# A change to a kernel

A Trainium2 kernel in raw Bass for eight cores. Each change is traced through the code before it is run; then its result is given, and at the end why.

## The inputs

From the reference program:

~~~python
kernel_name = 'mk_xattn_seq_d2_seqx_r8_c4b142'
~~~

The reference program's inputs, by name, type and shape, before any split over the cores:

~~~text
x: float32 [16, 256, 128]
ctx_768: float32 [16, 64, 96]
L0_xattn_pre_w1: float32 [96, 128]
L0_xattn_pre_w2: float32 [128, 128]
L0_xattn_norm_w: float32 [4, 128]
L0_xattn_in_proj_w: float32 [4, 512, 128]
L0_xattn_conv_w: float32 [4, 256, 4]
L0_xattn_conv_b: float32 [4, 256]
L0_xattn_x_proj_w: float32 [4, 40, 256]
L0_xattn_dt_proj_w: float32 [4, 256, 8]
L0_xattn_dt_proj_b: float32 [4, 256]
L0_xattn_A_log: float32 [4, 256, 16]
L0_xattn_D_param: float32 [4, 256]
L0_xattn_out_proj_w: float32 [4, 128, 256]
L0_xattn_final_norm_w: float32 [128]
L1_xattn_Wq1: float32 [128, 1024]
L1_xattn_Wk1: float32 [128, 1024]
L1_xattn_Wv1: float32 [128, 1024]
L1_xattn_Wo1: float32 [1024, 128]
L1_xattn_bo1: float32 [128]
L1_xattn_Wq2: float32 [128, 1024]
L1_xattn_Wk2: float32 [96, 1024]
L1_xattn_Wv2: float32 [96, 1024]
L1_xattn_Wo2: float32 [1024, 128]
L1_xattn_bo2: float32 [128]
L1_xattn_Wp: float32 [128, 1024]
L1_xattn_bp: float32 [1024]
L1_xattn_Wf: float32 [512, 128]
L1_xattn_bf: float32 [128]
L1_xattn_g1: float32 [128]
L1_xattn_b1: float32 [128]
L1_xattn_g2: float32 [128]
L1_xattn_b2: float32 [128]
L1_xattn_g3: float32 [128]
L1_xattn_b3: float32 [128]
~~~

## The kernel

This version passes the check below. Parts that the changes do not touch are left out, as marked.

~~~python
import concourse.bass as bass
from concourse import mybir
from contextlib import ExitStack
fp32 = mybir.dt.float32
bf16 = mybir.dt.bfloat16
ALU = mybir.AluOpType
ACT = mybir.ActivationFunctionType
AX = mybir.AxisListType
CORES = 8
P = 128
B = 16 // CORES
S = 256
SC = 64
T = S + SC
CD = 96
L = 4
DI = 256
NH = DI // P
NS = 16
DC = 4
DR = 8
EPS = 1e-5
BANK = 512
SIZES = [3, 3, 3, 3, 3, 1]
NG = len(SIZES)
PIECES = [(h, sum(SIZES[:g]), n) for h in range(NH) for g, n in enumerate(SIZES)]
NP = len(PIECES)
STEPS = L * B
RING = 6
HRING = 8
AHEAD = 4
C_SLOTS = {9: (0, 1), 10: (2, 3), 11: (4, 5)}
C_OUT = {8: (0, 1), 9: (2, 3), 10: (4, 5)}
SUM_SLOTS = {1: (0,), 2: (1,), 5: (2,), 6: (3,), 7: (4, 5), 8: (6,), 9: (7,), 10: (8,), 11: (9,)}
BC = 2 * NS
XPW = 3 * BC + DR
DTROW = 3 * BC
U_RMS, U_XI, U_Z, U_XP, U_DT, U_C = 0, 1, (3, 4), 5, 6, 8
NU = U_C + NG
CH_NORM, CH_BIAS, CH_D, NCH = 0, 1, 1 + NH, 1 + 2 * NH
def mamba_phase(nc, H, X, XN, vec, eye, ones, ctxT, dram):
    ctx = ExitStack()
    with ctx:
        def sb(name, shape, dt=fp32):
            return ctx.enter_context(nc.sbuf_tensor(name, shape, dt))
        def sem(name):
            return ctx.enter_context(nc.semaphore(name))
# ... lines 48 to 58 left out
        A = sb("A", [P, L * NH * NS])
# ... lines 60 to 63 left out
        F = sb("F", [P, T])
# ... lines 65 to 74 left out
        psB = [ctx.enter_context(nc.psum_tensor(f"psB{i}", [P, 2 * BANK], fp32)) for i in range(2)]
        psY = [ctx.enter_context(nc.psum_tensor(f"psY{i}", [P, BANK], fp32)) for i in range(NH)]
        psPP = ctx.enter_context(nc.psum_tensor("psP", [P, 2 * BANK], fp32))
# ... lines 78 to 95 left out
        def first_needed(U):
            return SC if U // B == L - 1 else 0
        def seq(U):
            return H[:, U % B, :]
# ... lines 100 to 108 left out
            def weights(l):
                for dst, src in ((ip[:, l], dram["ip"][l]), (cw[:, l], dram["cw"](l))):
                    sp.dma_start(dst, src).then_inc(front_in[l], 16)
                for dst, src in ((Wxp[:, l], dram["xp"][l]), (Wdt[DTROW:DTROW + DR + 1, l], dram["dtw"][l]),
                                 (Wop[:, l], dram["op"][l])):
                    sp.dma_start(dst, src).then_inc(proj_in[l], 16)
# ... lines 115 to 127 left out
            def normalise(f):
                pool.wait_ge(rstd_ready, f + 1)
                nc.gpsimd.tensor_tensor(xn[:, DC - 1:], seq(f), rs[:], ALU.mult).then_inc(xn_ready, 1)
            def times_u(f, h):
                pool.wait_ge(proj_evac, f * NU + U_DT + h + 1)
                nc.gpsimd.tensor_tensor(dtu[:, f % 2, h], dt[:, f % 2, h], u[:, f % 2, h],
                                        ALU.mult).then_inc(dtu_ready, 1)
            def gate(U, h):
                t0 = first_needed(U)
                pool.wait_ge(y_done, U * NH + h + 1)
                nc.gpsimd.tensor_tensor(yg[:, h, t0:], yg[:, h, t0:], sz[:, U % 2, h, t0:],
                                        ALU.mult).then_inc(g_ready, 1)
            def times_c(U, i):
                h, n0, n = PIECES[i]
                t0 = first_needed(U)
                if h == 0:
                    pool.wait_ge(proj_evac, U * NU + U_C + i + 1)
                pool.wait_ge(scan_done, U * NP + i + 1)
                nc.gpsimd.tensor_tensor(hs[:, (U * NP + i) % HRING, 0:n, t0:], hs[:, (U * NP + i) % HRING, 0:n, t0:],
                                        Cb[:, U % 2, n0:n0 + n, t0:], ALU.mult).then_inc(z_done, 1)
# ... lines 148 to 167 left out
        def _(act):
# ... lines 169 to 171 left out
            nc.scalar.activation(H[:, :, 0:SC], psP[1][:, 0:B * SC].rearrange("p (b t) -> p b t", t=SC),
                                 ACT.Copy).then_inc(pre_act, 1)
            nc.scalar.preload_act_table_set("natural_log_exp_and_others")
            act.wait_ge(consts_set, 1)
            act.wait_ge(small_in, 16 * 3)
            nc.scalar.activation(A[:], al[:], ACT.Exp).then_inc(a_exp, 1)
            act.wait_ge(a_exp, 1)
            nc.scalar.activation(A[:], A[:], ACT.Copy, scale=-1.0).then_inc(a_ready, 1)
            def evac(f, q, out, func=ACT.Identity, t0=0, **kw):
                act.wait_ge(proj_done, f * NU + q + 1)
                nc.scalar.activation(out, psP[q % 2][:out.shape[0], t0:T], func, **kw).then_inc(proj_evac, 1)
            def square(f):
                if f < B:
                    act.wait_ge(x_in, 16)
                    act.wait_ge(pre_act, 2)
                else:
                    act.wait_ge(h_updated, f - B + 1)
                nc.scalar.activation(sq[:], seq(f), ACT.Square).then_inc(sq_ready, 1)
            def rstd(f):
                evac(f, U_RMS, rs[:], ACT.Ln, scale=1.0 / P, bias=eps[:])
                act.wait_ge(proj_evac, f * NU + U_RMS + 1)
                nc.scalar.activation(rs[:], rs[:], ACT.Exp, scale=-0.5).then_inc(rstd_ready, 1)
            def front_out(f):
                par, l, t0 = f % 2, f // B, first_needed(f)
                def z_out(h):
                    evac(f, U_Z[h], sz[:, par, h, t0:], ACT.Silu, t0)
# ... lines 198 to 207 left out
                act.wait_ge(proj_evac, f * NU + U_XP + 1)
                nc.scalar.activation(part[:, par, :], F[0:3 * BC, :], ACT.Copy).then_inc(part_written, 1)
                for h in range(NH):
                    dt_out(f, h)
                next_part(f, 0)
                nc.scalar.preload_act_table_set("natural_log_exp_and_others")
            def next_part(f, j):
                rows = BC * (2 - j)
                act.wait_ge(res_ready, f * 2 + j + 1)
                nc.scalar.activation(part[0:rows, f % 2, :], res[0:rows, :], ACT.Copy).then_inc(part_written, 1)
            def dt_out(f, h):
                if f >= 2:
                    act.wait_ge(dtu_ready, (f - 1) * NH)
                    act.wait_ge(dA_ready, (f - 1) * NP)
                evac(f, U_DT + h, dt[:, f % 2, h], ACT.Softplus)
            def c_out(f, g):
                t0 = first_needed(f)
                n0, n = sum(SIZES[:g]), SIZES[g]
                act.wait_ge(proj_done, f * NU + U_C + g + 1)
                nc.scalar.activation(Cb[:, f % 2, n0:n0 + n, t0:],
                                     psPP[:, 0:n * (T - t0)].rearrange("p (n t) -> p n t", t=T - t0),
                                     ACT.Copy).then_inc(proj_evac, 1)
            def decay(U, i):
                h, n0, n = PIECES[i]
                l = U // B
                if U * NP + i >= RING:
                    act.wait_ge(scan_done, U * NP + i - RING + 1)
                if n0 == 0:
                    act.wait_ge(proj_evac, U * NU + U_DT + h + 1)
                for m in range(n):
                    a = (l * NH + h) * NS + n0 + m
                    last = nc.scalar.activation(dA[:, i % RING, m, 1:T], dt[:, U % 2, h, 1:T], ACT.Exp,
                                                scale=A[:, a:a + 1])
                last.then_inc(dA_ready, 1)
# ... lines 242 to 267 left out
            def fin_deviation(j):
                act.wait_ge(fin_sum, (1, 3)[j])
                nc.scalar.activation(frs, fsum, ACT.Ln, bias=eps[:], scale=1.0 / P).then_inc(fin_ln, 1)
                act.wait_ge(fin_ln, j + 1)
                nc.scalar.activation(frs, frs, ACT.Exp, scale=-0.5).then_inc(fin_rs, 1)
            act.wait_ge(h_updated, STEPS - 1)
            nc.scalar.activation(fsq, H[:, fb, SC:T], ACT.Square).then_inc(fin_sq, 1)
# ... lines 275 to 283 left out
            def fold(l):
                dve.wait_ge(front_in[l], 16 * 2)
                norm = ch[:, l, CH_NORM:CH_NORM + 1]
                nc.vector.scalar_tensor_tensor(cw[:, l], ip[:, l, 0:DI].unsqueeze(1).broadcast_to([P, DC, DI]), norm,
                                               cw[:, l], ALU.mult, ALU.mult)
                nc.vector.tensor_scalar(ip[:, l, DI:2 * DI], ip[:, l, DI:2 * DI], norm, None, ALU.mult).then_inc(folded, 1)
            def remainder(f, j):
                rows = BC * (2 - j)
                dve.wait_ge(part_written, f * 3 + j + 1)
                nc.vector.tensor_tensor(res[0:rows, :], (F if j == 0 else res)[0:rows, :], part[0:rows, f % 2, :],
                                        ALU.subtract).then_inc(res_ready, 1)
            def skip(U, h):
                t0, l = first_needed(U), U // B
                dve.wait_ge(reduce_done, U * NP + (h + 1) * NG)
                nc.vector.scalar_tensor_tensor(yg[:, h, t0:], u[:, U % 2, h, t0:], ch[:, l, CH_D + h:CH_D + h + 1],
                                               psY[h][:, t0:T], ALU.mult, ALU.add).then_inc(y_done, 1)
            def residual(U):
                t0 = first_needed(U)
                dve.wait_ge(out_done, U + 1)
                nc.vector.tensor_tensor(seq(U)[:, t0:], seq(U)[:, t0:], psP[0][:, t0:T],
                                        ALU.add).then_inc(h_updated, 1)
            def drive(U, i):
                h, n0, n = PIECES[i]
                if n0 == 0:
                    dve.wait_ge(dtu_ready, U * NH + h + 1)
                dve.wait_ge(B_ready, U * NP + i + 1)
                bank = psB[i % 2][:, 0:n * T].rearrange("p (n t) -> p n t", t=T)
                nc.vector.tensor_tensor(bank, bank, dtu[:, U % 2, h:h + 1, :].broadcast_to([P, n, T]),
                                        ALU.mult).then_inc(dbu_done, 1)
            def scan(U, i):
                h, n0, n = PIECES[i]
                dve.wait_ge(dbu_done, U * NP + i + 1)
                dve.wait_ge(dA_ready, U * NP + i + 1)
                if U * NP + i >= HRING:
                    dve.wait_ge(reduce_done, U * NP + i - HRING + 1)
                nc.vector.tensor_tensor_scan(hs[:, (U * NP + i) % HRING, 0:n].rearrange("p n t -> p (n t)"),
                                             dA[:, i % RING, 0:n].rearrange("p n t -> p (n t)"),
                                             psB[i % 2][:, 0:n * T], 0.0, ALU.mult, ALU.add).then_inc(scan_done, 1)
            def fin_norm():
                dve.wait_ge(later_in, 16 * len(dram["later"]))
                dve.wait_ge(fin_rs, 1)
                nc.vector.scalar_tensor_tensor(X[:, fb], H[:, fb, SC:T], vec[:, V_FN:V_FN + 1], frs, ALU.mult,
                                               ALU.mult).then_inc(fin_x, 1)
            def fin_centre():
                dve.wait_ge(fin_sum, 2)
                nc.vector.scalar_tensor_tensor(fxc, fsum, -1.0 / P, X[:, fb], ALU.mult, ALU.add).then_inc(fin_xc, 1)
            def fin_scale():
                dve.wait_ge(fin_rs, 2)
                nc.vector.scalar_tensor_tensor(fxc, fxc, vec[:, V_G:V_G + 1], frs, ALU.mult,
                                               ALU.mult).then_inc(fin_scaled, 1)
                dve.wait_ge(fin_scaled, 1)
                nc.vector.tensor_scalar(XN[:, fb], fxc, vec[:, V_B:V_B + 1], None, ALU.add)
# ... lines 336 to 365 left out
        def _(pe):
            pe.wait_ge(pre_in, 16 * 3)
            nc.tensor.matmul(psP[0][:, 0:B * SC], w1[:], ctxT[:], start=True, stop=True).then_inc(pre_mm, 1)
            pe.wait_ge(pre_act, 1)
            nc.tensor.matmul(psP[1][:, 0:B * SC], w2[:], pre[:], start=True, stop=True).then_inc(pre_mm, 1)
            pe.wait_ge(pre_act, 2)
            pe.wait_ge(consts_set, 1)
            pe.wait_ge(zero_set, 1)
            pe.wait_ge(small_in, 16 * 3)
            def use(f, q):
                if f * NU + q >= 2:
                    pe.wait_ge(proj_evac, f * NU + max(q - 1, 0))
                return psP[q % 2]
            def rms(f):
                bank = use(f, U_RMS)
                pe.wait_ge(sq_ready, f + 1)
                nc.tensor.matmul(bank[:, 0:T], ones[:], sq[:], start=True, stop=True).then_inc(proj_done, 1)
            def in_x(f, h):
                bank = use(f, U_XI + h)
                pe.wait_ge(xn_ready, f + 1)
                pe.wait_ge(folded, f // B + 1)
                for t in range(DC):
                    last = nc.tensor.matmul(bank[:, 0:T], cw[:, f // B, t, h * P:(h + 1) * P], xn[:, t:t + T],
                                            start=(t == 0), stop=(t == DC - 1))
                last.then_inc(proj_done, 1)
            def in_z(f, h):
                t0 = first_needed(f)
                bank = use(f, U_Z[h])
                nc.tensor.matmul(bank[:, t0:T], ip[:, f // B, DI + h * P:DI + (h + 1) * P], xn[:, DC - 1 + t0:],
                                 start=True, stop=True).then_inc(proj_done, 1)
            def x_proj(f):
                bank = use(f, U_XP)
                pe.wait_ge(proj_evac, f * NU + U_XI + NH)
                pe.wait_ge(proj_in[f // B], 16 * 3)
                for h in range(NH):
                    last = nc.tensor.matmul(bank[0:XPW, 0:T], Wxp[:, f // B, h, :], u[:, f % 2, h, :],
                                            start=(h == 0), stop=(h == NH - 1))
                last.then_inc(proj_done, 1)
            def dt_proj(f, h):
                bank = use(f, U_DT + h)
                pe.wait_ge(proj_evac, f * NU + U_XP + 1)
                rows = slice(DTROW, DTROW + DR + 1)
                nc.tensor.matmul(bank[:, 0:T], Wdt[rows, f // B, h * P:(h + 1) * P], F[rows, :],
                                 start=True, stop=True).then_inc(proj_done, 1)
            def bcast(banks, rows, par, t0=0):
                W = T - t0
                for m, row in enumerate(rows):
                    lo = m * W
                    while lo < (m + 1) * W:
                        hi = min((m + 1) * W, (lo // BANK + 1) * BANK)
                        last = nc.tensor.matmul(banks[:, lo:hi], sel[:, row, :],
                                                part[:, par, t0 + lo - m * W:t0 + hi - m * W], start=True, stop=True)
                        lo = hi
                return last
            def c_bcast(f, g):
                n0 = NS + sum(SIZES[:g])
                pe.wait_ge(proj_evac, f * NU + U_C + g)
                pe.wait_ge(part_written, f * 3 + 3)
                bcast(psPP, range(n0, n0 + SIZES[g]), f % 2, first_needed(f)).then_inc(proj_done, 1)
            def b_bcast(U, i):
                h, n0, n = PIECES[i]
                if U * NP + i >= 2:
                    pe.wait_ge(scan_done, U * NP + i - 1)
                if i == 0:
                    pe.wait_ge(part_written, U * 3 + 3)
                bcast(psB[i % 2], range(n0, n0 + n), U % 2).then_inc(B_ready, 1)
            def reduce(U, i):
                h, n0, n = PIECES[i]
                t0 = first_needed(U)
                if n0 == 0 and U > 0:
                    pe.wait_ge(y_done, (U - 1) * NH + h + 1)
                pe.wait_ge(z_done, U * NP + i + 1)
                for m in range(n):
                    last = nc.tensor.matmul(psY[h][:, t0:T], eye[:], hs[:, (U * NP + i) % HRING, m, t0:],
                                            start=(n0 + m == 0), stop=(n0 + m == NS - 1))
                last.then_inc(reduce_done, 1)
            def out_proj(U, h):
                t0 = first_needed(U)
                if h == 0:
                    pe.wait_ge(proj_evac, min(U + 2, STEPS) * NU)
                    if U == STEPS - 1:
                        pe.wait_ge(h_updated, U)
                pe.wait_ge(g_ready, U * NH + h + 1)
                last = nc.tensor.matmul(psP[0][:, t0:T], Wop[:, U // B, h, :], yg[:, h, t0:],
                                        start=(h == 0), stop=(h == NH - 1))
                if h == NH - 1:
                    last.then_inc(out_done, 1)
            def fin_sums(j):
                if j == 0:
                    pe.wait_ge(proj_evac, STEPS * NU)
                if j == 1:
                    pe.wait_ge(fin_x, 1)
                else:
                    pe.wait_ge(fin_sq, 1 + j // 2)
                nc.tensor.matmul(fsum, ones[:], X[:, fb] if j == 1 else fsq, start=True, stop=True).then_inc(fin_sum, 1)
            rms(0)
            in_x(0, 0)
# ... lines 463 to 514 left out
HEADS = 16
DH = 64
INNER = HEADS * DH
PAIRS = HEADS // 2
QT = S // P
FFI = 4 * P
FC = FFI // P
TOK = B * S
QSCALE = DH ** -0.5
V_FN, V_G, V_B, V_BO, V_BF, V_BP, NVEC = 0, 1, 4, 7, 9, 10, 18
NQKV = 12
RINGP = 4
HALF = PAIRS // 2
CG = 2 * QT
def attention_phase(nc, H, X, XN, eye, ones, ctxT, vec, wq, wk, wv, wo, load, ca, ff, out):
    ctx = ExitStack()
    with ctx:
        def sb(name, shape):
            return ctx.enter_context(nc.sbuf_tensor(name, shape, fp32))
        def sem(name):
            return ctx.enter_context(nc.semaphore("at_" + name))
        def bank(name):
            return ctx.enter_context(nc.psum_tensor("at_" + name, [P, BANK], fp32))
# ... lines 538 to 541 left out
        xc, xsq, rs = sb("xc", [P, B, S]), sb("xsq", [P, B, S]), sb("at_rs", [P, B, S])
        q, k = sb("q", [P, 2, PAIRS, S]), sb("k", [P, 2, PAIRS, S])
        v = sb("v", [P, 2, QT, INNER])
        nmax = sb("nmax", [P, HEADS, QT])
        rsum, rinv = sb("rsum", [P, QT, HEADS]), sb("rinv", [P, QT, HEADS])
        pr, prT = sb("pr", [P, RINGP, QT, S]), sb("prT", [P, RINGP, QT, S])
        oT = sb("oT", [P, 2, PAIRS, S])
        kT, vT = sb("kT", [P, PAIRS, B * SC]), sb("vT", [P, PAIRS, B * SC])
        G = sb("G", [P, B, PAIRS, 2, SC])
        VW = sb("VW", [P, B, PAIRS, P])
        cmax = sb("cmax", [P, CG, HEADS // 2])
        csum, cinv = sb("csum", [P, CG, HEADS // 2]), sb("cinv", [P, CG, HEADS // 2])
        cp = sb("cp", [P, CG, HEADS // 2, SC])
        cpT = sb("cpT", [P, 2, HALF, S])
        gl, m = sb("gl", [P, B, FC, S]), sb("m", [P, B, FC, S])
        y = sb("y", [P, B, S])
        bS, bT, bO = ([bank(f"{n}{i}") for i in range(2)] for n in "STO")
        bR, bW = bank("R"), bank("W")
        ca_in, ff_in, stored = sem("ca_in"), sem("ff_in"), sem("stored")
        eps_set, h_sq, h_sum, h_ln, h_rs, x_ready = (sem(n) for n in ("eps_set", "h_sq", "h_sum", "h_ln", "h_rs",
                                                                     "x_ready"))
        mean_sum, xc_ready, sq_ready, var_sum = (sem(n) for n in ("mean_sum", "xc_ready", "sq_ready", "var_sum"))
        ln_done, rs_ready, scaled, xn_ready = (sem(n) for n in ("ln_done", "rs_ready", "scaled", "xn_ready"))
        proj_done, q_evac, kv_evac = sem("proj_done"), sem("q_evac"), sem("kv_evac")
        s_done, max_done, exp_done = sem("s_done"), sem("max_done"), sem("exp_done")
        rinv_done, norm_done = sem("rinv_done"), sem("norm_done")
        t_done, t_evac, av_done, o_evac = sem("t_done"), sem("t_evac"), sem("av_done"), sem("o_evac")
        wo_done, wo_evac = sem("wo_done"), sem("wo_evac")
        ctx_done, ctx_act, ctx_dve = sem("ctx_done"), sem("ctx_act"), sem("ctx_dve")
# ... lines 571 to 576 left out
        NJ = B * PAIRS
        NH2 = B * HEADS
        NC = B * CG
        def ln(which, b):
            return which * B + b - 1
        def cunit(n):
            return n // CG, n % CG // QT, n % QT
        def gate_bank(b, two):
            return bO[two] if b == 0 else (bR, bW)[two]
        @block.sync
        def _(sp):
            for dst, src in load[0]:
                sp.dma_start(dst, src).then_inc(ca_in, 16)
            for dst, src in load[1]:
                sp.dma_start(dst, src).then_inc(ff_in, 16)
            for b in range(B):
                sp.wait_ge(y_done, b + 1)
                sp.dma_start(out[:, b * S:(b + 1) * S], y[:, b]).then_inc(stored, 16)
            sp.wait_ge(ca_in, 16 * len(load[0]))
            sp.wait_ge(ff_in, 16 * len(load[1]))
            sp.wait_ge(stored, 16 * B)
# ... lines 598 to 601 left out
            def normalise(h):
                pool.wait_ge(rinv_done, h + 1)
                r = h % RINGP
                nc.gpsimd.tensor_tensor(pr[:, r], pr[:, r], rinv[:, :, h % HEADS:h % HEADS + 1].broadcast_to([P, QT, S]),
                                        ALU.mult).then_inc(norm_done, 1)
            def cnormalise(n):
                pool.wait_ge(cinv_done, n + 1)
                t = cp[:, n % CG]
                nc.gpsimd.tensor_tensor(t, t, cinv[:, n % CG, :].unsqueeze(2).broadcast_to([P, HEADS // 2, SC]),
                                        ALU.mult).then_inc(cnorm_done, 1)
# ... lines 612 to 616 left out
        def _(pe):
            def rms():
                pe.wait_ge(h_sq, 1)
                nc.tensor.matmul(bS[1][:, 0:S], ones[:], hsq[:], start=True, stop=True).then_inc(h_sum, 1)
            def mean(which, b):
                if which == 0:
                    pe.wait_ge(x_ready, b)
                    dst = bT[b]
                else:
                    pe.wait_ge(wo_evac if which == 1 else co_evac, b + 1)
                    dst = bR
                nc.tensor.matmul(dst[:, 0:S], ones[:], X[:, b], start=True, stop=True).then_inc(mean_sum, 1)
            def variance(which, b):
                pe.wait_ge(sq_ready, ln(which, b) + 1)
                dst = bO[b] if which == 0 else bR
                nc.tensor.matmul(dst[:, 0:S], ones[:], xsq[:, b], start=True, stop=True).then_inc(var_sum, 1)
            def proj_bank(b, n):
                return bW if b == 0 and n % 2 else bR
            def project(b, n):
                left = n - 1 if b == 0 else n
                if left >= 5:
                    pe.wait_ge(kv_evac, b * 8 + left - 4)
                elif left >= 1:
                    pe.wait_ge(q_evac, b * 4 + left)
                elif b > 0:
                    pe.wait_ge(kv_evac, b * 8)
                dst = proj_bank(b, n)
                if n == 0 and b > 0:
                    pe.wait_ge(xn_ready, ln(0, b) + 1)
                if n < 8:
                    w = (wq, wk)[n // 4]
                    for i in range(2):
                        c = (n % 4 * 2 + i) * P
                        last = nc.tensor.matmul(dst[:, i * S:(i + 1) * S], w[:, c:c + P], XN[:, b], start=True, stop=True)
                else:
                    t, half = (n - 8) // 2, n % 2
                    last = nc.tensor.matmul(dst[:], XN[:, b, t * P:(t + 1) * P], wv[:, half * BANK:(half + 1) * BANK],
                                            start=True, stop=True)
                last.then_inc(proj_done, 1)
            def scores(h):
                b, p2, lo = h // HEADS, h % HEADS // 2, h % 2 * DH
                if h >= 2:
                    pe.wait_ge(exp_done, h - 1)
                if h % HEADS == 0:
                    pe.wait_ge(q_evac, b * 4 + 4)
                    pe.wait_ge(kv_evac, b * 8 + 8)
                for t in range(QT):
                    last = nc.tensor.matmul(bS[h % 2][:, t * S:(t + 1) * S], q[lo:lo + DH, b % 2, p2, t * P:(t + 1) * P],
                                            k[lo:lo + DH, b % 2, p2, :], start=True, stop=True)
                last.then_inc(s_done, 1)
            def transposes(h):
                if h >= 2:
                    pe.wait_ge(t_evac, h - 1)
                pe.wait_ge(norm_done, h + 1)
                for kt in range(QT):
                    for t in range(QT):
                        last = nc.tensor.transpose(bT[h % 2][:, kt * S + t * P:kt * S + (t + 1) * P],
                                                   pr[:, h % RINGP, t, kt * P:(kt + 1) * P], eye[:])
                last.then_inc(t_done, 1)
            def attend(J):
                b, p2 = J // PAIRS, J % PAIRS
                if J >= 2:
                    pe.wait_ge(o_evac, J - 1)
                pe.wait_ge(t_evac, 2 * J + 2)
                for kt in range(QT):
                    for e in range(2):
                        h = 2 * p2 + e
                        last = nc.tensor.matmul(bO[J % 2][e * DH:(e + 1) * DH, 0:S], v[:, b % 2, kt, h * DH:(h + 1) * DH],
                                                prT[:, h % RINGP, kt, :], start=(kt == 0), stop=(kt == QT - 1))
                last.then_inc(av_done, 1)
            def output(b):
                pe.wait_ge(o_evac, (b + 1) * PAIRS)
                for p2 in range(PAIRS):
                    last = nc.tensor.matmul(bW[:, 0:S], wo[:, p2, :], oT[:, b % 2, p2, :],
                                            start=(p2 == 0), stop=(p2 == PAIRS - 1))
                last.then_inc(wo_done, 1)
            def context_kv(w, part, dst):
                for i in range(HALF):
                    c = (part * HALF + i) * P
                    last = nc.tensor.matmul(dst[:, i * B * SC:(i + 1) * B * SC], w[:, c:c + P], ctxT[:],
                                            start=True, stop=True)
                last.then_inc(ctx_done, 1)
            def context_g(part):
                for i in range(HALF):
                    for e, dst in enumerate((bR, bW)):
                        lo, p2 = e * DH, part * HALF + i
                        last = nc.tensor.matmul(dst[:, i * B * SC:(i + 1) * B * SC], wq2[lo:lo + DH, p2, :],
                                                kT[lo:lo + DH, p2, :], start=True, stop=True)
                last.then_inc(ctx_done, 1)
            def context_vw(r):
                b, part = r // 2, r % 2
                if r == 0:
                    pe.wait_ge(o_evac, NJ)
                    pe.wait_ge(ctx_dve, 2)
                else:
# ... lines 712 to 719 left out
            def cscores(n):
                b, part, t = cunit(n)
                if n < 2:
                    pe.wait_ge(exp_done, NH2)
                else:
                    pe.wait_ge(csub_done, n - 1)
                if n % CG == 0:
                    pe.wait_ge(xn_ready, ln(1, b) + 1)
                    pe.wait_ge(ctx_act, 6)
                nc.tensor.matmul(bS[n % 2][:], XN[:, b, t * P:(t + 1) * P],
                                 G[:, b, part * HALF:(part + 1) * HALF].rearrange("p a e s -> p (a e s)"),
                                 start=True, stop=True).then_inc(cs_done, 1)
            def ctransposes(n):
                if n < 2:
                    pe.wait_ge(t_evac, NH2)
                else:
                    pe.wait_ge(ct_evac, n - 1)
                pe.wait_ge(cnorm_done, n + 1)
                for i in range(HALF):
                    last = nc.tensor.transpose(bT[n % 2][:, i * P:(i + 1) * P],
                                               cp[:, n % CG, 2 * i:2 * i + 2, :].rearrange("p e s -> p (e s)"), eye[:])
                last.then_inc(ct_done, 1)
            def coutput(b, part):
                pe.wait_ge(ct_evac, b * CG + part * QT + QT)
                pe.wait_ge(ctx_act, 6 + 2 * b + part + 1)
                pe.wait_ge(ctx_dve, 2 + 2 * b + part + 1)
# ... lines 746 to 754 left out
            def chunks(b, two, dst, first):
                for e in range(2):
                    lo = first + (2 * two + e) * P
                    last = nc.tensor.matmul(dst[:, e * S:(e + 1) * S], wp[:, lo:lo + P], XN[:, b], start=True, stop=True)
                return last
            def gate(b, two):
                if two == 0:
                    pe.wait_ge(xn_ready, ln(2, b) + 1)
                    if b == 0:
                        pe.wait_ge(ctx_act, 10)
                        pe.wait_ge(ctx_dve, 6)
                elif b > 0:
                    pe.wait_ge(co_evac, B)
                chunks(b, two, gate_bank(b, two), FFI).then_inc(g_done, 1)
            def value(b, two):
                if b == 0:
                    pe.wait_ge(csub_done, NC)
                else:
                    pe.wait_ge(m_done, (b - 1) * FC + 2 * two + 2)
                chunks(b, two, bS[two], 0).then_inc(a_done, 1)
            def feed(b):
                if b == 0:
                    pe.wait_ge(ct_evac, NC)
                for c in range(FC):
                    pe.wait_ge(m_done, b * FC + c + 1)
                    last = nc.tensor.matmul(bT[b][:, 0:S], wf[:, c, :], m[:, b, c, :], start=(c == 0), stop=(c == FC - 1))
                last.then_inc(f_done, 1)
            for n in range(NQKV):
                project(0, n)
                if n == 1:
                    rms()
                if n == 4:
                    mean(0, 1)
                if n == 6:
                    variance(0, 1)
            scores(0)
            scores(1)
            for h in range(NH2):
                if h < NQKV:
                    project(1, h)
                if h + 2 < NH2:
                    scores(h + 2)
                if h >= 4 and h % 2 == 0:
                    attend(h // 2 - 2)
                if h >= 1:
                    transposes(h - 1)
                if h == HEADS:
                    pe.wait_ge(ca_in, 16 * len(load[0]))
                    context_kv(wk2, 0, bR)
                    context_kv(wk2, 1, bW)
                if h == HEADS + 2:
                    pe.wait_ge(ctx_act, 1)
                    context_kv(wv2, 0, bR)
                    pe.wait_ge(ctx_act, 2)
                    context_kv(wv2, 1, bW)
# ... lines 810 to 813 left out
                    mean(1, 0)
                if h == HEADS + 9:
                    variance(1, 0)
                if h == HEADS + 11:
                    pe.wait_ge(ln_done, ln(1, 0) + 1)
                    context_g(0)
                if h == HEADS + 13:
                    pe.wait_ge(ctx_act, 4)
                    context_g(1)
            attend(NJ - 2)
            transposes(NH2 - 1)
            cscores(0)
            cscores(1)
            attend(NJ - 1)
            cscores(2)
            pe.wait_ge(ctx_act, 6)
            output(1)
            cscores(3)
            context_vw(0)
            mean(1, 1)
# ... lines 834 to 869 left out
        def _(act):
            act.wait_ge(eps_set, 1)
            def rsqrt_mean(i, r, src, summed, logged, ready):
                act.wait_ge(summed, i + 1)
                nc.scalar.activation(r, src[:, 0:S], ACT.Ln, bias=eps[:], scale=1.0 / P).then_inc(logged, 1)
                act.wait_ge(logged, i + 1)
                nc.scalar.activation(r, r, ACT.Exp, scale=-0.5).then_inc(ready, 1)
            def square(which, b):
                act.wait_ge(xc_ready, ln(which, b) + 1)
                nc.scalar.activation(xsq[:, b], xc[:, b], ACT.Square).then_inc(sq_ready, 1)
            def deviation(which, b):
                rsqrt_mean(ln(which, b), rs[:, b], bO[b] if which == 0 else bR, var_sum, ln_done, rs_ready)
            def q_out(b, n):
                act.wait_ge(proj_done, b * NQKV + n + 1)
                src = bW if b == 0 and n % 2 else bR
                nc.scalar.activation(q[:, b % 2, 2 * n:2 * n + 2, :].rearrange("p a s -> p (a s)"), src[:],
                                     ACT.Copy, scale=QSCALE).then_inc(q_evac, 1)
            def probabilities(h):
                act.wait_ge(max_done, h + 1)
                if h >= RINGP:
                    act.wait_ge(t_done, h - RINGP + 1)
                for t in range(QT):
                    last = nc.scalar.activation(pr[:, h % RINGP, t, :], bS[h % 2][:, t * S:(t + 1) * S], ACT.Exp,
                                                bias=nmax[:, h % HEADS, t:t + 1],
                                                accum_out=rsum[:, t, h % HEADS:h % HEADS + 1])
                last.then_inc(exp_done, 1)
            def heads_out(J):
                act.wait_ge(av_done, J + 1)
                nc.scalar.activation(oT[:, J // PAIRS % 2, J % PAIRS, :], bO[J % 2][:, 0:S], ACT.Copy).then_inc(o_evac, 1)
            def keys_out(part):
                act.wait_ge(ctx_done, part + 1)
                nc.scalar.activation(kT[:, part * HALF:(part + 1) * HALF].rearrange("p a s -> p (a s)"),
                                     (bR, bW)[part][:], ACT.Copy, scale=QSCALE).then_inc(ctx_act, 1)
            def g_out(part):
                act.wait_ge(ctx_done, 5 + part)
                for e, src in enumerate((bR, bW)):
                    nc.scalar.activation(G[:, :, part * HALF:(part + 1) * HALF, e, :].rearrange("p b a s -> p a b s"),
                                         src[:].rearrange("p (a b s) -> p a b s", b=B, s=SC), ACT.Copy).then_inc(ctx_act, 1)
            def vw_out(r):
                act.wait_ge(ctx_done, 7 + r)
                nc.scalar.activation(VW[0:DH, r // 2, r % 2 * HALF:(r % 2 + 1) * HALF, :].rearrange("p a d -> p (a d)"),
                                     bO[0][0:DH, :], ACT.Copy).then_inc(ctx_act, 1)
            def cexponentials(n):
                act.wait_ge(csub_done, n + 1)
                t = cp[:, n % CG].rearrange("p h s -> p (h s)")
                nc.scalar.activation(t, t, ACT.Exp).then_inc(cexp_done, 1)
            def cprobs_out(n):
                b, part, t = cunit(n)
                act.wait_ge(ct_done, n + 1)
                if 2 * b + part >= 2:
                    act.wait_ge(co_half, 2 * b + part - 1)
                nc.scalar.activation(cpT[:, (2 * b + part) % 2, :, t * P:(t + 1) * P],
                                     bT[n % 2][:].rearrange("p (a s) -> p a s", s=P), ACT.Copy).then_inc(ct_evac, 1)
            def gelu(b):
                for c in range(FC):
                    act.wait_ge(g_done, b * FC // 2 + c // 2 + 1)
                    nc.scalar.activation(gl[:, b, c, :], gate_bank(b, c // 2)[:, c % 2 * S:(c % 2 + 1) * S], ACT.Gelu,
                                         bias=vec[:, V_BP + FC + c:V_BP + FC + c + 1]).then_inc(gelu_done, 1)
            q_out(0, 0)
            q_out(0, 1)
            rsqrt_mean(0, hrs[:], bS[1], h_sum, h_ln, h_rs)
            q_out(0, 2)
            q_out(0, 3)
            square(0, 1)
            deviation(0, 1)
            for h in range(NH2):
                probabilities(h)
                if h < 4:
                    q_out(1, h)
                if h >= 5 and h % 2 == 1:
                    heads_out((h - 5) // 2)
                if h == HEADS:
                    keys_out(0)
                    keys_out(1)
                if h == HEADS + 8:
                    square(1, 0)
                if h == HEADS + 10:
                    deviation(1, 0)
                if h == HEADS + 12:
                    g_out(0)
                if h == HEADS + 14:
                    g_out(1)
            heads_out(NJ - 2)
            heads_out(NJ - 1)
            cexponentials(0)
            cexponentials(1)
# ... lines 956 to 982 left out
        def _(dve):
            def rmsnorm(b):
                dve.wait_ge(h_rs, b)
                nc.vector.scalar_tensor_tensor(X[:, b], H[:, b, SC:T], vec[:, V_FN:V_FN + 1], hrs[:],
                                               ALU.mult, ALU.mult).then_inc(x_ready, 1)
            def centre(which, b):
                dve.wait_ge(mean_sum, ln(which, b) + 1)
                src = bT[b] if which == 0 else bR
                nc.vector.scalar_tensor_tensor(xc[:, b], src[:, 0:S], -1.0 / P, X[:, b],
                                               ALU.mult, ALU.add).then_inc(xc_ready, 1)
            def scale_shift(which, b):
                i = ln(which, b)
                dve.wait_ge(rs_ready, i + 1)
                nc.vector.scalar_tensor_tensor(xc[:, b], xc[:, b], vec[:, V_G + which:V_G + which + 1], rs[:, b],
                                               ALU.mult, ALU.mult).then_inc(scaled, 1)
                dve.wait_ge(scaled, i + 1)
                nc.vector.tensor_scalar(XN[:, b], xc[:, b], vec[:, V_B + which:V_B + which + 1], None,
                                        ALU.add).then_inc(xn_ready, 1)
            def kv_out(b, n):
                dve.wait_ge(proj_done, b * NQKV + 4 + n + 1)
                if n < 4:
                    dst = k[:, b % 2, 2 * n:2 * n + 2, :].rearrange("p a s -> p (a s)")
                else:
                    dst = v[:, b % 2, (n - 4) // 2, n % 2 * BANK:(n % 2 + 1) * BANK]
                src = bW if b == 0 and n % 2 else bR
                nc.vector.tensor_copy(dst, src[:]).then_inc(kv_evac, 1)
            def maximum(h):
                dve.wait_ge(s_done, h + 1)
                nc.vector.tensor_reduce(nmax[:, h % HEADS, :], bS[h % 2][:].rearrange("p (t s) -> p t s", s=S), axis=AX.X,
                                        op=ALU.max, negate=True).then_inc(max_done, 1)
            def inverse(h):
                dve.wait_ge(exp_done, h + 1)
                c = slice(h % HEADS, h % HEADS + 1)
                nc.vector.reciprocal(rinv[:, :, c], rsum[:, :, c]).then_inc(rinv_done, 1)
            def probs_out(h):
                dve.wait_ge(t_done, h + 1)
                if h >= RINGP:
                    dve.wait_ge(av_done, h // 2 - 1)
                nc.vector.tensor_copy(prT[:, h % RINGP].rearrange("p a s -> p (a s)"), bT[h % 2][:]).then_inc(t_evac, 1)
            def residual(b, done, count, bias, added):
                dve.wait_ge(done, count)
                nc.vector.scalar_tensor_tensor(X[:, b], bW[:, 0:S], vec[:, bias:bias + 1], X[:, b],
                                               ALU.add, ALU.add).then_inc(added, 1)
            def values_out(part):
                dve.wait_ge(ctx_done, 3 + part)
                nc.vector.tensor_copy(vT[:, part * HALF:(part + 1) * HALF].rearrange("p a s -> p (a s)"),
                                      (bR, bW)[part][:]).then_inc(ctx_dve, 1)
            def vw_out(r):
                dve.wait_ge(ctx_done, 7 + r)
                nc.vector.tensor_copy(VW[DH:P, r // 2, r % 2 * HALF:(r % 2 + 1) * HALF, :].rearrange("p a d -> p (a d)"),
                                      bO[1][DH:P, :]).then_inc(ctx_dve, 1)
            def subtract_max(n):
                s = bS[n % 2][:].rearrange("p (h s) -> p h s", s=SC)
                dve.wait_ge(cs_done, n + 1)
                nc.vector.tensor_reduce(cmax[:, n % CG, :], s, axis=AX.X, op=ALU.max).then_inc(cmax_done, 1)
                dve.wait_ge(cmax_done, n + 1)
                if n >= CG:
                    dve.wait_ge(ct_done, n - CG + 1)
                nc.vector.tensor_tensor(cp[:, n % CG], s, cmax[:, n % CG, :].unsqueeze(2).broadcast_to([P, HEADS // 2, SC]),
                                        ALU.subtract).then_inc(csub_done, 1)
            def sums(n):
                dve.wait_ge(cexp_done, n + 1)
                nc.vector.tensor_reduce(csum[:, n % CG, :], cp[:, n % CG], axis=AX.X, op=ALU.add).then_inc(csum_done, 1)
                dve.wait_ge(csum_done, n + 1)
                nc.vector.reciprocal(cinv[:, n % CG, :], csum[:, n % CG, :]).then_inc(cinv_done, 1)
            def gated(b):
                for c in range(FC):
                    dve.wait_ge(a_done, b * FC // 2 + c // 2 + 1)
                    dve.wait_ge(gelu_done, b * FC + c + 1)
                    nc.vector.scalar_tensor_tensor(m[:, b, c, :], bS[c // 2][:, c % 2 * S:(c % 2 + 1) * S],
                                                   vec[:, V_BP + c:V_BP + c + 1], gl[:, b, c, :],
                                                   ALU.add, ALU.mult).then_inc(m_done, 1)
            def finish(b):
                dve.wait_ge(f_done, b + 1)
                nc.vector.scalar_tensor_tensor(y[:, b], bT[b][:, 0:S], vec[:, V_BF:V_BF + 1], X[:, b],
                                               ALU.add, ALU.add).then_inc(y_done, 1)
            rmsnorm(1)
            for n in range(8):
                kv_out(0, n)
                if n == 0:
                    centre(0, 1)
                if n == 3:
                    scale_shift(0, 1)
            maximum(0)
            for h in range(NH2):
                if h + 1 < NH2:
                    maximum(h + 1)
                if 4 <= h < NQKV:
                    kv_out(1, h - 4)
                if h >= 2:
                    probs_out(h - 2)
                inverse(h)
                if h == HEADS + 3:
                    values_out(0)
                    values_out(1)
                if h == HEADS + 5:
                    residual(0, wo_done, 1, V_BO, wo_evac)
                if h == HEADS + 8:
                    centre(1, 0)
                if h == HEADS + 11:
                    scale_shift(1, 0)
            probs_out(NH2 - 2)
            probs_out(NH2 - 1)
            subtract_max(0)
            subtract_max(1)
            sums(0)
            subtract_max(2)
            sums(1)
            residual(1, wo_done, 2, V_BO, wo_evac)
            subtract_max(3)
            sums(2)
# ... lines 1094 to 1118 left out
def build(nc, ins, out):
    ctx = ExitStack()
    with ctx:
        def sb(name, shape):
            return ctx.enter_context(nc.sbuf_tensor(name, shape, fp32))
# ... lines 1124 to 1127 left out
        H = sb("H", [P, B, T])
        X, XN = (sb(n, [P, B, S]) for n in ("X", "XN"))
# ... lines 1130 to 1133 left out
        def taps(l):
            s = ins["cw"][l:l + 1].rearrange("a k e -> a (k e)").broadcast_to([P, DC * DI])
            return s.rearrange("p (k e) -> p k e", e=DI)
# ... lines 1137 to 1146 left out
def kernel(**inputs):
# ... lines 1148 to 1184 left out
    ins = {k: nc.dram_tensor(f"in_{k}", v.shape, mybir.dt.from_np(v.dtype), kind="ExternalInput").ap()
           for k, v in arrays.items()}
    out = nc.dram_tensor("out_0", (P, TOK), fp32, kind="ExternalOutput").ap()
# ... lines 1188 to 1192 left out
~~~

## The check

Each version is built for the chip and then run in the instruction-level simulator with its race detector on. The run must end, and the outputs must be finite and agree with the reference within bounds. A version can fail by a data race, a semaphore race, a deadlock, NaN or inf, wrong values, a read of memory that it has not written, or a refusal by the build. The simulator fills memory that was never written with NaN and refuses most reads of bytes that still belong to an earlier tile.

## Change 1, to the kernel above

~~~diff
--- before.py
+++ after.py
@@ -555,7 +555,8 @@
         cpT = sb("cpT", [P, 2, HALF, S])
         gl, m = sb("gl", [P, B, FC, S]), sb("m", [P, B, FC, S])
         y = sb("y", [P, B, S])
-        bS, bT, bO = ([bank(f"{n}{i}") for i in range(2)] for n in "STO")
+        bS = [bank(f"S{i}") for i in range(4)]
+        bT, bO = [bank("T0"), bS[2]], [bank("O0"), bS[3]]
         bR, bW = bank("R"), bank("W")
         ca_in, ff_in, stored = sem("ca_in"), sem("ff_in"), sem("stored")
         eps_set, h_sq, h_sum, h_ln, h_rs, x_ready = (sem(n) for n in ("eps_set", "h_sq", "h_sum", "h_ln", "h_rs",
@@ -653,35 +654,41 @@
                     last = nc.tensor.matmul(dst[:], XN[:, b, t * P:(t + 1) * P], wv[:, half * BANK:(half + 1) * BANK],
                                             start=True, stop=True)
                 last.then_inc(proj_done, 1)
-            def scores(h):
-                b, p2, lo = h // HEADS, h % HEADS // 2, h % 2 * DH
-                if h >= 2:
-                    pe.wait_ge(exp_done, h - 1)
-                if h % HEADS == 0:
+            def scores(J):
+                b, p2 = J // PAIRS, J % PAIRS
+                if J == 1:
+                    pe.wait_ge(ln_done, 1)
+                if J >= 2:
+                    pe.wait_ge(exp_done, 2 * J - 2)
+                if p2 == 0:
                     pe.wait_ge(q_evac, b * 4 + 4)
                     pe.wait_ge(kv_evac, b * 8 + 8)
                 for t in range(QT):
-                    last = nc.tensor.matmul(bS[h % 2][:, t * S:(t + 1) * S], q[lo:lo + DH, b % 2, p2, t * P:(t + 1) * P],
-                                            k[lo:lo + DH, b % 2, p2, :], start=True, stop=True)
-                last.then_inc(s_done, 1)
+                    for e in range(2):
+                        lo = e * DH
+                        last = nc.tensor.matmul(bS[(2 * J + e) % 4][:, t * S:(t + 1) * S],
+                                                q[lo:lo + DH, b % 2, p2, t * P:(t + 1) * P],
+                                                k[lo:lo + DH, b % 2, p2, :], start=True, stop=True)
+                        if t == QT - 1:
+                            last.then_inc(s_done, 1)
             def transposes(h):
-                if h >= 2:
-                    pe.wait_ge(t_evac, h - 1)
+                if h >= 1:
+                    pe.wait_ge(t_evac, h)
                 pe.wait_ge(norm_done, h + 1)
                 for kt in range(QT):
                     for t in range(QT):
-                        last = nc.tensor.transpose(bT[h % 2][:, kt * S + t * P:kt * S + (t + 1) * P],
+                        last = nc.tensor.transpose(bT[0][:, kt * S + t * P:kt * S + (t + 1) * P],
                                                    pr[:, h % RINGP, t, kt * P:(kt + 1) * P], eye[:])
                 last.then_inc(t_done, 1)
             def attend(J):
                 b, p2 = J // PAIRS, J % PAIRS
-                if J >= 2:
-                    pe.wait_ge(o_evac, J - 1)
+                if J >= 1:
+                    pe.wait_ge(o_evac, J)
                 pe.wait_ge(t_evac, 2 * J + 2)
                 for kt in range(QT):
                     for e in range(2):
                         h = 2 * p2 + e
-                        last = nc.tensor.matmul(bO[J % 2][e * DH:(e + 1) * DH, 0:S], v[:, b % 2, kt, h * DH:(h + 1) * DH],
+                        last = nc.tensor.matmul(bO[0][e * DH:(e + 1) * DH, 0:S], v[:, b % 2, kt, h * DH:(h + 1) * DH],
                                                 prT[:, h % RINGP, kt, :], start=(kt == 0), stop=(kt == QT - 1))
                 last.then_inc(av_done, 1)
             def output(b):
@@ -787,17 +794,7 @@
                     mean(0, 1)
                 if n == 6:
                     variance(0, 1)
-            scores(0)
-            scores(1)
-            for h in range(NH2):
-                if h < NQKV:
-                    project(1, h)
-                if h + 2 < NH2:
-                    scores(h + 2)
-                if h >= 4 and h % 2 == 0:
-                    attend(h // 2 - 2)
-                if h >= 1:
-                    transposes(h - 1)
+            def beside(h):
                 if h == HEADS:
                     pe.wait_ge(ca_in, 16 * len(load[0]))
                     context_kv(wk2, 0, bR)
@@ -820,8 +817,21 @@
                 if h == HEADS + 13:
                     pe.wait_ge(ctx_act, 4)
                     context_g(1)
-            attend(NJ - 2)
-            transposes(NH2 - 1)
+            scores(0)
+            scores(1)
+            for J in range(NJ):
+                if J < NQKV // 2:
+                    project(1, 2 * J)
+                transposes(2 * J)
+                beside(2 * J)
+                if J + 2 < NJ:
+                    scores(J + 2)
+                if J < NQKV // 2:
+                    project(1, 2 * J + 1)
+                transposes(2 * J + 1)
+                if J >= 1:
+                    attend(J - 1)
+                beside(2 * J + 1)
             cscores(0)
             cscores(1)
             attend(NJ - 1)
@@ -889,13 +899,13 @@
                 if h >= RINGP:
                     act.wait_ge(t_done, h - RINGP + 1)
                 for t in range(QT):
-                    last = nc.scalar.activation(pr[:, h % RINGP, t, :], bS[h % 2][:, t * S:(t + 1) * S], ACT.Exp,
+                    last = nc.scalar.activation(pr[:, h % RINGP, t, :], bS[h % 4][:, t * S:(t + 1) * S], ACT.Exp,
                                                 bias=nmax[:, h % HEADS, t:t + 1],
                                                 accum_out=rsum[:, t, h % HEADS:h % HEADS + 1])
                 last.then_inc(exp_done, 1)
             def heads_out(J):
                 act.wait_ge(av_done, J + 1)
-                nc.scalar.activation(oT[:, J // PAIRS % 2, J % PAIRS, :], bO[J % 2][:, 0:S], ACT.Copy).then_inc(o_evac, 1)
+                nc.scalar.activation(oT[:, J // PAIRS % 2, J % PAIRS, :], bO[0][:, 0:S], ACT.Copy).then_inc(o_evac, 1)
             def keys_out(part):
                 act.wait_ge(ctx_done, part + 1)
                 nc.scalar.activation(kT[:, part * HALF:(part + 1) * HALF].rearrange("p a s -> p (a s)"),
@@ -936,8 +946,8 @@
                 probabilities(h)
                 if h < 4:
                     q_out(1, h)
-                if h >= 5 and h % 2 == 1:
-                    heads_out((h - 5) // 2)
+                if h >= 4 and h % 2 == 0:
+                    heads_out((h - 4) // 2)
                 if h == HEADS:
                     keys_out(0)
                     keys_out(1)
@@ -1008,7 +1018,7 @@
                 nc.vector.tensor_copy(dst, src[:]).then_inc(kv_evac, 1)
             def maximum(h):
                 dve.wait_ge(s_done, h + 1)
-                nc.vector.tensor_reduce(nmax[:, h % HEADS, :], bS[h % 2][:].rearrange("p (t s) -> p t s", s=S), axis=AX.X,
+                nc.vector.tensor_reduce(nmax[:, h % HEADS, :], bS[h % 4][:].rearrange("p (t s) -> p t s", s=S), axis=AX.X,
                                         op=ALU.max, negate=True).then_inc(max_done, 1)
             def inverse(h):
                 dve.wait_ge(exp_done, h + 1)
@@ -1018,7 +1028,7 @@
                 dve.wait_ge(t_done, h + 1)
                 if h >= RINGP:
                     dve.wait_ge(av_done, h // 2 - 1)
-                nc.vector.tensor_copy(prT[:, h % RINGP].rearrange("p a s -> p (a s)"), bT[h % 2][:]).then_inc(t_evac, 1)
+                nc.vector.tensor_copy(prT[:, h % RINGP].rearrange("p a s -> p (a s)"), bT[0][:]).then_inc(t_evac, 1)
             def residual(b, done, count, bias, added):
                 dve.wait_ge(done, count)
                 nc.vector.scalar_tensor_tensor(X[:, b], bW[:, 0:S], vec[:, bias:bias + 1], X[:, b],
@@ -1064,14 +1074,15 @@
                 if n == 3:
                     scale_shift(0, 1)
             maximum(0)
+            maximum(1)
             for h in range(NH2):
-                if h + 1 < NH2:
-                    maximum(h + 1)
+                if h + 2 < NH2:
+                    maximum(h + 2)
+                inverse(h)
+                if h >= 1:
+                    probs_out(h - 1)
                 if 4 <= h < NQKV:
                     kv_out(1, h - 4)
-                if h >= 2:
-                    probs_out(h - 2)
-                inverse(h)
                 if h == HEADS + 3:
                     values_out(0)
                     values_out(1)
@@ -1081,7 +1092,6 @@
                     centre(1, 0)
                 if h == HEADS + 11:
                     scale_shift(1, 0)
-            probs_out(NH2 - 2)
             probs_out(NH2 - 1)
             subtract_max(0)
             subtract_max(1)
~~~

### Trace

1. Hunks in order.
 - Banks: `bS` becomes S0..S3, `bT = [T0, S2]`, `bO = [O0, S3]`, with R and W kept.
 - `scores(J)` handles a head pair into `bS[(2J+e)%4]`, with waits on `ln_done` and `exp_done`. It gives two `s_done` increments.
 - `transposes` uses only T0 and waits `t_evac >= h`. `attend` uses only O0 and waits `o_evac >= J`.
 - The PE side work moves into `beside(h)`, and the PE loop runs over J.
 - ACT: `probabilities` reads `bS[h%4]`, and `heads_out` reads `bO[0]` at even h.
 - DVE: `maximum` reads `bS[h%4]` two ahead, and `probs_out` reads T0 one behind. `inverse` comes earlier, `kv_out` later.

2. Bank count. S0-S3, T0, O0, R, W make eight banks of 512 fp32, the whole PSUM of 8 x 2 KiB per partition. The names are distinct and SBUF does not grow. The count was eight before too, so space closes.

3. Early aliases: does `scores(1)` overwrite S2 or S3 while the LayerNorm still uses them? `mean(0,1)` writes `bT[1]` = S2 and `variance(0,1)` writes `bO[1]` = S3. The index is `ln(0,1)` = 0, so the first `ln_done` increment is the Ln that reads S3. The S2 reader is `centre(0,1)`, which increments `xc_ready`. ACT `square` waits on that and increments `sq_ready`; PE `variance` waits on that and increments `var_sum`; Ln waits on that. `if J == 1: pe.wait_ge(ln_done, 1)` therefore covers both readers.

4. S1 holds the `rms` sum read by ACT into `hrs`. `scores(0)` writes S0 and S1 after `q_evac >= 4`. ACT waits on its own `h_ln` before `q_out(0,2)`, so that Ln has completed. Closed.

5. Legality of the paired scores. e=0 uses rows 0-63 and e=1 uses rows 64-127, different row tiles. The Trainium skill's PSUM page warns that different row tiles must not write one bank at the same time. Here e=0 goes to S0 (or S2) and e=1 to S1 (or S3), so the banks differ. Each `t` writes 256 disjoint columns with `start=True, stop=True`, so nothing accumulates across a cleared region.

 The first `s_done` increment of a pair is on the e=0, t=1 matmul. The TensorE page states that matmuls complete in program order, so both halves of the even bank are in. The next increment covers the odd bank. `maximum(h)` waits `h+1`, which matches.

6. Reuse of the score banks. `scores(J+2)` takes the banks of J and waits `exp_done >= 2(J+2)-2 = 2J+2`, the exponentials of heads 2J and 2J+1. Each waited `max_done`, so the DVE read is covered too. `nmax` and `rsum` slots recur after 16 heads, beyond the ring waits.

7. T0 and O0. `transposes(h)` waits `t_evac >= h`, meaning `probs_out(h-1)` finished. `attend(J)` waits `o_evac >= J`, meaning `heads_out(J-1)` finished. The `prT` slot h%4 was last read by `attend((h-4)//2)`; `av_done >= h//2-1` is exactly its count. The `pr` slot is protected by `t_done >= h-3`.

8. First trips, for a cycle. `project(1,0)` needs `kv_evac` 8 and `xn_ready` 1, both from the DVE prologue. `transposes(0)` needs `norm_done` 1: DVE h=0 runs `maximum(2)`, satisfied by `scores(1)` before the loop, then `inverse(0)`. `scores(2)` needs `exp_done` 2: ACT runs head 0, `q_out(1,0)` (projection issued), head 1. `project(1,1)` needs `q_evac` 5, present. `transposes(1)` needs `t_evac` 1, `probs_out(0)` at DVE h=1.

 J=1: `transposes(2)` needs `probs_out(1)` at DVE h=2, behind `maximum(4)`, satisfied by `scores(2)`. `scores(3)` needs `exp_done` 4; head 3 precedes `q_out(1,3)` in ACT's order, so the later `project(1,3)` does not block it. `attend(0)` needs `t_evac` 2, present.

9. J=2 and J=3 start the rings. ACT h=4 needs `t_done` 1, then `heads_out(0)` needs `av_done` 1 from J=1. `transposes(4)` needs `t_evac` 4, from `probs_out(3)` at DVE h=4, before `kv_out(1,0)`. `project(1,5)` needs `kv_evac` 9; that `kv_out` needs `proj_done` 17, from `project(1,4)`, issued earlier. `probs_out(4)` needs `av_done` 1. At J=3, `heads_out(1)` at ACT h=6 needs `attend(1)` from J=2.

 At J=5, `project(1,11)` needs `kv_evac` 15, `kv_out(1,6)` at DVE h=10, which needs `proj_done` 23 from `project(1,10)`. At J=6, `scores(8)` needs `q_evac` 8 and `kv_evac` 16, both complete with DVE h=11. No cycle.

10. The moved side work. `beside(16)` follows `transposes(16)`, so head 16's exponential precedes it and ACT's `keys_out` follows that. `scores(10)` then needs `exp_done` 18, whose head 17 waits behind `keys_out`; both context projections are already issued. R and W are free because `scores(8)` waited `kv_evac` 16. `values_out` at DVE h=19 needs `beside(18)`, which needs only `probs_out(17)` and `inverse(18)`.

 The lines between `context_kv(wv2, 1, bW)` and `mean(1, 0)` are left out. The residual at DVE h=21 follows `probs_out(20)`, so every PE transposition up to 21 can pass first.

11. `centre(1,0)` at DVE h=24 follows `maximum(26)`, given by `scores(13)` at J=11. ACT `square` at 24 precedes head 25, which `scores(14)` needs. `beside(25)` gives `var_sum` for ACT h=26; before it, `attend(11)` needs `o_evac` 11 from `heads_out(10)` at ACT h=24. `heads_out(11)` at ACT h=26 needs that `attend(11)`, already issued.

 `beside(27)` waits `ln_done` 2 and feeds `g_out(0)` at 28. `beside(29)` waits `ctx_act` 4 (two keys plus two G copies) and feeds `g_out(1)` at 30. All producers precede.

12. The tail: is any head dropped? In-loop `heads_out` ends at (30-4)/2 = 13, then 14 and 15 follow. `probs_out` ends at 30 in the loop, then 31; its `av_done` 14 comes from `attend(13)` at J=14. PE's loop ends with `transposes(31)` and `attend(14)`, then `attend(15)` waits `o_evac` 15 and `t_evac` 32. All 32 heads and 16 pairs are covered.

13. Late aliases. `cscores(0)` waits `exp_done` 32 on PE, so heads 30 and 31 have left S2 and S3 before `ctransposes(1)` writes S2 or `context_vw` writes S3 through `bO[1]`. `cscores`, `value` and `subtract_max` use only `bS[0]` and `bS[1]`, so S2 and S3 serve T1's and O1's old roles unshared. The middle of `context_vw` is left out; its printed waits include `o_evac` NJ.

14. Weighing. No fault was met. The riskiest new access is `scores(1)` overwriting S2 and S3 after the LayerNorm sums; `pe.wait_ge(ln_done, 1)` closes it, and `exp_done` 32 closes the aliases at the end. The remaining doubt is in the omitted side-work lines. The forecast is a pass.

Verdict before the run: it passes the check (chance of passing: 90 in 100).

### Result

The version passed the check. It also gave the right result on a Trainium2 chip.

## Why change 1 passed

A near version deadlocked:

~~~text
DeadlockException: Deadlock detected!
simulate(): machine quiescent with 27 timeline(s) still parked — deadlock:
  core 0 I-3252: parked on SemWait { wait: SyncWait { sync_type: semaphore, id: 195, ant_name: Some("at_y_done"), wait_mode: sem_ge_imm, wait_value: Some(1), wait_reg: None }, receive_overhead_ns: 0 }
  core 0 I-3271: parked on SemWait { wait: SyncWait { sync_type: semaphore, id: 168, ant_name: Some("at_rinv_done"), wait_mode: sem_ge_imm, wait_value: Some(5), wait_reg: None }, receive_overhead_ns: 35 }
[cut]
~~~

From that version to this one:

~~~diff
--- before.py
+++ after.py
@@ -824,7 +824,7 @@
                     project(1, 2 * J)
                 transposes(2 * J)
+                beside(2 * J)
                 if J + 2 < NJ:
                     scores(J + 2)
-                beside(2 * J)
                 if J < NQKV // 2:
                     project(1, 2 * J + 1)
@@ -1079,9 +1079,9 @@
                 if h + 2 < NH2:
                     maximum(h + 2)
+                inverse(h)
+                if h >= 1:
+                    probs_out(h - 1)
                 if 4 <= h < NQKV:
                     kv_out(1, h - 4)
-                if h >= 2:
-                    probs_out(h - 2)
-                inverse(h)
                 if h == HEADS + 3:
                     values_out(0)
@@ -1093,5 +1093,4 @@
                 if h == HEADS + 11:
                     scale_shift(1, 0)
-            probs_out(NH2 - 2)
             probs_out(NH2 - 1)
             subtract_max(0)
~~~

The riskiest point is queue order between PE and DVE around the single transpose bank. `transposes(h)` now waits `pe.wait_ge(t_evac, h)`, so each `probs_out` must finish before the next head can be transposed.

In the near version, DVE at h=4 came, after `maximum(6)`, to `kv_out(1, 0)`, with `probs_out(2)` and then `inverse(4)` behind it. `kv_out(1, 0)` waits `proj_done` 17, given by `project(1, 4)`, which PE issues at J=2. PE sits before it at `transposes(3)`, waiting `t_evac` 3 from `probs_out(2)`. Each waits for the other, and `inverse(4)` is never reached. The message fits: a wait on `at_rinv_done` for 5 is `normalise(4)`. The other timelines are likely followers, `at_y_done` among them.

Here `inverse(h)` and `probs_out(h - 1)` precede `kv_out`, so `probs_out(2)` runs at h=3 and `transposes(3)` passes.

The place of `beside(2 * J)` matters too. With `scores(J + 2)` first, `scores(10)` would wait `exp_done` 18, head 17 would sit behind `keys_out(0)` on ACT, and that waits for the `context_kv` in `beside(16)`. The near run stopped earlier, so this second cycle is not run. The deciding rule, each queue's program order against its waits, comes from the code.

The trace in hindsight. The forecast was right. Steps 8 and 9 decided it by following each wait to an earlier producer: `probs_out(3)` "at DVE h=4, before `kv_out(1,0)`" puts `probs_out(2)` at h=3, ahead of `kv_out(1, 0)`, and that is the order the near version lacked. Step 10 also gave the context cycle's protection: both projections "are already issued".

Step 10 is false where `beside(18)` "needs only `probs_out(17)` and `inverse(18)`": it also waits `ctx_act` 1 and 2, given by `keys_out(0)` and `keys_out(1)` at ACT h=16, so nothing changes.

Steps 10 and 13 leaned on left-out lines, the side work before `mean(1, 0)` and the middle of `context_vw`. The pass settles that doubt for the simulator, and the chip gave the right result.

To carry over. When a change takes a double-buffered PSUM bank down to one, check on every queue that the evacuation of head h does not stand behind a wait whose producer is issued after the next write to that bank.
